# A change to a kernel

A Trainium2 kernel in raw Bass. Each change is traced through the code before it is run; then its result is given, and at the end why.

## The inputs

From the reference program:

~~~python
kernel_name = 'mk_xattn_ffn_d1_seqx_r4_6466b8'
~~~

The reference program's inputs, by name, type and shape:

~~~text
x: float32 [16, 128, 512]
ctx_2048: float32 [16, 128, 512]
L0_xattn_Wq: float32 [512, 512]
L0_xattn_Wk: float32 [128, 512]
L0_xattn_Wv: float32 [128, 512]
L0_xattn_Wfc: float32 [512, 512]
L0_xattn_bfc: float32 [512]
L0_ffn_w_gating: float32 [2, 512, 2048]
L0_ffn_w_linear: float32 [2048, 512]
~~~

## The kernel

This version passes the check below. Parts that the changes do not touch are left out, as marked.

~~~python
from contextlib import ExitStack
import concourse.bass as bass
from concourse import mybir
F32 = mybir.dt.float32
F32R = mybir.dt.float32r
F16 = mybir.dt.float16
BF16 = mybir.dt.bfloat16
FP8 = mybir.dt.float8e4
ALU = mybir.AluOpType
ACT = mybir.ActivationFunctionType
AX_X = mybir.AxisListType.X
P = 128
D = 512
KT = D // P
BATCHES = 16
SEQ = 128
NB = 4
TOK = NB * SEQ
BLOCKS = BATCHES // NB
HEADS, GROUPS, HD = 32, 8, 16
HPG = HEADS // GROUPS
PAIRS = GROUPS // 2
HIDDEN = 2048
HT = HIDDEN // P
EPS = 1e-5
FP8_MAX = 240.0
NEG, ONE, QUARTER = -1.0, 1.0, HD ** -0.5
TILES = NB * GROUPS
LAG = 3
PBUF = LAG + 1
VPARTS = 3
VW = VPARTS * HD + 1
UHEADS = 2 * HPG
USES = HEADS // UHEADS
CHUNK = 1024
MAX_ROWS = 4
SROWS = 96
W_KV, W_Q, W_FC, W_GATE, W_LIN = 0, 1, 3, 5, 5 + HT
CHUNKS = W_LIN + HT // 2
W_EARLY = 8
LIN_PIECES = [(0, 3), (3, 6), (6, 9), (9, 11), (11, 13), (13, 16), (0, 0), (0, 0)]
SLOTS = TILES + LAG + 1
K_MOVES = PAIRS * 2 * 3
Q_MOVES = PAIRS * 3
SCORES_BESIDE = {5: [(0, 0), (0, 1)], 6: [(0, 2), (0, 3)], 7: [(0, 4), (0, 5)], 8: [(0, 6), (0, 7)],
                 10: [(1, 0)], 11: [(1, 1)], 12: [(1, 2)], 13: [(1, 3)], 14: [(1, 4)], 15: [(1, 5)]}
SCORES_IN_SLOT = {0: (1, 6), 1: (1, 7)}
SCORES_IN_SLOT.update({2 + s: (2, s) for s in range(GROUPS)})
SCORES_IN_SLOT.update({11 + s: (3, s) for s in range(GROUPS)})
MAX_BESIDE = 10
MAX_IN_SLOT = {2: 1, 11: 2, 20: 3}
CONTEXT_IN_SLOT = {20: 0, 22: 1, 24: 2, 26: 3}
STATS_IN_SLOT = {21: 0, 23: 1, 25: 2, 27: 3}
K_SLOT = TILES + 1
def xattn_ffn_kernel(nc, x_d, ctx_d, w_d, bfc_d, out_d):
    ctx = ExitStack()
    with ctx:
        def sb(name, shape, dt):
            return ctx.enter_context(nc.sbuf_tensor(name, shape, dt))
        def shared(first, second):
            with ExitStack() as inner:
                a = [inner.enter_context(nc.sbuf_tensor(*s)) for s in first]
            b = [ctx.enter_context(nc.sbuf_tensor(*s)) for s in second]
            return a + b
        def sem(name):
            return ctx.enter_context(nc.semaphore(name))
# ... lines 67 to 71 left out
        wlin8 = sb("wlin8", [P, HT, D], FP8)
        bias = sb("bias", [P, D], F32)
        ident = sb("ident", [P, P], F32)
        max_sel = sb("max_sel", [P, 2, P], F32)
        half_neg = sb("half_neg", [P, NB], F32)
        stage, act8 = shared([("stage", [P, 2, CHUNK], F32)], [("act8", [P, HT, TOK], FP8)])
        xin = sb("xin", [P, NB, D], F32)
        x1 = sb("x1", [P, NB, D], F32)
        xn2 = sb("xn2", [P, D], F32)
        cin = sb("cin", [P, KT, TOK], F32)
        cq = sb("cq", [P, 2, KT, TOK], F32R)
        xT, p32, phi, plo = shared(
            [("xT", [P, 2, KT, TOK], F32R)],
            [("p32", [P, PBUF, TOK], F32), ("phi", [P, PBUF, TOK], F16), ("plo", [P, PBUF, TOK], F16)])
        khl = sb("khl", [P, 2, TOK], F32R)
        xn, qs = shared([("xn", [P, NB, D], F32)], [("qs", [P, PAIRS, HPG, TOK], F32R)])
        ks = sb("ks", [P, PAIRS, 2, TOK], F32R)
        vt = sb("vt", [P, NB, GROUPS, VW], BF16)
        vhalf, vsum, vrest, gate, ff, prod = shared(
            [("vhalf", [P, NB, P], F32), ("vsum", [P, NB, P], F32), ("vrest", [P, NB, P], F32)],
            [("gate", [P, 2, TOK], BF16), ("ff", [P, 2, TOK], BF16), ("prod", [P, 2, TOK], BF16)])
        mx = sb("mx", [P, 2, PAIRS, HPG], F32)
        mneg = sb("mneg", [P, P], F32R)
        mrow = sb("mrow", [64, 2, P], F32R)
# ... lines 96 to 98 left out
        aoT = sb("aoT", [P, 2, KT, P], F32R)
        x2T = sb("x2T", [P, KT, TOK], FP8)
        y = sb("y", [P, D], BF16)
        bn1 = sb("bn1", [P, NB, 6], F32)
# ... lines 103 to 109 left out
        bank = [ctx.enter_context(nc.psum_tensor(f"bank{i}", [P, D], F32)) for i in range(8)]
        A, T, O, G = bank[0:2], bank[2:4], bank[4:6], bank[6:8]
        x_in = [sem(f"x_in{b}") for b in range(NB)]
        x1_in = [sem(f"x1_in{b}") for b in range(NB)]
        c_in = sem("c_in")
        w_in = [sem(f"w_in{i}") for i in range(2)]
        b_in = sem("b_in")
        k_stacked = sem("k_stacked")
        q_stacked = sem("q_stacked")
        m_stacked = [sem(f"m_stacked{i}") for i in range(2)]
        stored = [sem(f"stored{b}") for b in range(NB)]
        zeroed = sem("zeroed")
        filled = sem("filled")
        consts = sem("consts")
        w_hi = sem("w_hi")
        w_used = sem("w_used")
        sel_in = sem("sel_in")
        c_hi, c_lo = sem("c_hi"), sem("c_lo")
        stat1, mv1_ok, var1_ok, rstd1_ok, xn_ok = (
            sem("stat1"), sem("mv1_ok"), sem("var1_ok"), sem("rstd1_ok"), sem("xn_ok"))
        xT_done, xT_hi, xT_lo = sem("xT_done"), sem("xT_hi"), sem("xT_lo")
        k_done, k_hi, k_lo = sem("k_done"), sem("k_hi"), sem("k_lo")
        v_done, v_half, v_sum, v_hi, v_rest, v_mid, v_ok = (
            sem("v_done"), sem("v_half"), sem("v_sum"), sem("v_hi"), sem("v_rest"), sem("v_mid"), sem("v_ok"))
        q_done, q_hi, q_lo = sem("q_done"), sem("q_hi"), sem("q_lo")
        xb_ok = sem("xb_ok")
        s_done, max_ok, mhi_ok, mneg_ok, mT_done, mrow_ok = (
# ... lines 137 to 147 left out
        def tok(b):
            return slice(b * SEQ, (b + 1) * SEQ)
        def is_first(t):
            return isinstance(t, int) and t == 0
        block = ctx.enter_context(nc.Block())
        @block.sync
        def _(sp):
            def load_chunk(c):
                if c >= 2:
                    sp.wait_ge(w_used, c - 1)
                sp.dma_start(stage[:, c % 2, :], w_d[c]).then_inc(w_in[c % 2], 16)
            def stack_k(t):
                sp.wait_ge(k_lo, t + 1)
                if is_first(t):
                    sp.wait_ge(zeroed, 1)
                for pair in range(PAIRS):
                    for par in range(2):
                        for slot, part in enumerate((0, 0, 1)):
                            src, dst = 32 * pair + HD * par, 32 * slot + HD * par
                            sp.dma_start(ks[dst:dst + HD, pair, par, :].bitcast(F32),
                                         khl[src:src + HD, part, :].bitcast(F32)).then_inc(k_stacked, 16)
            def stack_q(t, js):
                sp.wait_ge(q_lo, HPG * t + js.stop)
                for pair in range(PAIRS):
                    for slot, part in enumerate((0, 1, 0)):
                        sp.dma_start(qs[32 * slot:32 * slot + 32, pair, js, :].bitcast(F32),
                                     cq[32 * pair:32 * pair + 32, part, js, :].bitcast(F32)).then_inc(q_stacked, 16)
            def stack_max(t, i):
                sp.wait_ge(mrow_ok, NB * t + i + 1)
                n = PAIRS * HPG
                for r in range(MAX_ROWS):
                    sp.dma_start(qs[SROWS + r:SROWS + r + 1, :, :, tok(i)].rearrange("o a j k -> o (a j) k").bitcast(F32),
                                 mrow[r * n:(r + 1) * n, i % 2, :].bitcast(F32)).then_inc(m_stacked[i % 2], 16)
            def store(f, i):
                sp.wait_ge(out_ok, NB * f + i + 1)
                sp.dma_start(out_d[f, i], x1[:, i, :]).then_inc(stored[i], 16)
            def next_input(t, i):
                sp.wait_ge(xn_ok, NB * t + i + 1)
                sp.dma_start(xin[:, i, :], x_d[t + 1, i]).then_inc(x_in[i], 16)
            def residual_input(t, i):
                if not is_first(t):
                    sp.wait_ge(stored[i], 16 * t)
                sp.dma_start(x1[:, i, :], x_d[t, i]).then_inc(x1_in[i], 16)
            def moves(t, last):
                first = is_first(t)
                stack_k(t)
                if first:
                    stack_q(t, slice(0, HPG // 2))
                    stack_q(t, slice(HPG // 2, HPG))
                    for c in range(W_FC, W_EARLY):
                        load_chunk(c)
                else:
                    stack_q(t, slice(0, HPG))
                if not last:
                    sp.wait_ge(c_lo, KT * (t + 1))
                    sp.dma_start(cin[:, :, :], ctx_d[t + 1]).then_inc(c_in, 16)
                    for b in range(NB):
                        next_input(t, b)
                stack_max(t, 0)
                for n in range(SLOTS):
                    i, g = divmod(n, GROUPS)
                    if first and W_EARLY + n < CHUNKS:
                        load_chunk(W_EARLY + n)
                    if n - 1 in MAX_IN_SLOT:
                        stack_max(t, MAX_IN_SLOT[n - 1])
                    if g == 0 and i and not first:
                        store(t - 1, i - 1)
                    if g == 2 and 1 <= i < NB:
                        residual_input(t, i - 1)
                residual_input(t, NB - 1)
            for b in range(2):
                sp.dma_start(xin[:, b, :], x_d[0, b]).then_inc(x_in[b], 16)
            load_chunk(W_KV)
            sp.dma_start(cin[:, :, :], ctx_d[0]).then_inc(c_in, 16)
            for b in range(2, NB):
                sp.dma_start(xin[:, b, :], x_d[0, b]).then_inc(x_in[b], 16)
            load_chunk(W_Q)
            sp.dma_start(bias[:, :], bfc_d.partition_broadcast(P)).then_inc(b_in, 16)
            load_chunk(W_Q + 1)
            moves(0, False)
            with sp.Fori(1, BLOCKS - 1) as t:
# ... lines 229 to 232 left out
            for i in range(NB):
                sp.wait_ge(stored[i], 16 * BLOCKS)
        @block.tensor
        def _(pe):
            def three(out, a, b, first, last):
                pe.matmul(out, a[1], b[0], start=first, stop=False)
                pe.matmul(out, a[0], b[1], start=False, stop=False)
                return pe.matmul(out, a[0], b[0], start=False, stop=last)
            def project_k(t):
                if is_first(t):
                    pe.wait_ge(w_used, W_KV + 1)
                else:
                    pe.wait_ge(phi_ok, TILES * t)
                for k in range(KT):
                    pe.wait_ge(c_lo, KT * t + k + 1)
                    mm = three(T[0][:, :], [wk[:, p, k, :] for p in range(2)], [cq[:, p, k, :] for p in range(2)],
                               k == 0, k == KT - 1)
                mm.then_inc(k_done, 1)
            def project_v(t):
                if not is_first(t):
                    pe.wait_ge(orec_ok, NB * USES * t)
                for b in range(NB):
                    out = O[b // 2][:, 2 * P * (b % 2):2 * P * (b % 2) + 2 * P]
                    for k in range(KT):
                        for part in (1, 0):
                            mm = pe.matmul(out, cq[:, part, k, tok(b)], wv[:, k, :, :].rearrange("p a n -> p (a n)"),
                                           start=k == 0 and part == 1, stop=k == KT - 1 and part == 0)
                    if b % 2:
                        mm.then_inc(v_done, 1)
            def turn_x(t, b):
                pe.wait_ge(xn_ok, NB * t + b + 1)
                if b == 0 and not is_first(t):
                    pe.wait_ge(mrow_ok, NB * t)
                if b >= 2:
                    pe.wait_ge(xT_lo, NB * t + b - 1)
                if is_first(t) and b == 0:
                    pe.wait_ge(consts, 1)
                for k in range(KT):
                    mm = pe.transpose(A[b % 2][:, k * P:(k + 1) * P], xn[:, b, k * P:(k + 1) * P], ident[:, :])
                mm.then_inc(xT_done, 1)
            def project_q(t, j):
                if j == 0:
                    pe.wait_ge(xT_lo, NB * t + NB)
                    if is_first(t):
                        pe.wait_ge(w_used, W_Q + 2)
                if j >= 2:
                    pe.wait_ge(q_lo, HPG * t + j - 1)
                for k in range(KT):
                    mm = three(A[j % 2][:, :], [wq[:, p, k, j * P:(j + 1) * P] for p in range(2)],
                               [xT[:, p, k, :] for p in range(2)], k == 0, k == KT - 1)
                mm.then_inc(q_done, 1)
            def scores(t, i, s):
                pair, j0 = s // 2, 2 * (s % 2)
                n = GROUPS * i + s
                if n == 0:
                    pe.wait_ge(k_stacked, 16 * K_MOVES * (t + 1))
                    pe.wait_ge(q_stacked, 16 * Q_MOVES * (t + 2))
                if n >= 2:
                    pe.wait_ge(max_ok, TILES * t + n - 1)
                if i and s == 1:
                    pe.wait_ge(mrow_ok, NB * t + i)
                for j in range(2):
                    mm = pe.matmul(A[(s + 1) % 2][:, 2 * SEQ * j:2 * SEQ * (j + 1)], qs[0:SROWS, pair, j0 + j, tok(i)],
                                   ks[0:SROWS, pair, :, tok(i)], start=True, stop=True)
                mm.then_inc(s_done, 1)
            def turn_max(t, i):
                pe.wait_ge(mneg_ok, NB * t + i + 1)
                pe.transpose(A[0][:, 0:P], mneg[:, :].bitcast(F32), ident[:, :]).then_inc(mT_done, 1)
            def scores_t(t, n):
                i, g = divmod(n, GROUPS)
                if g == 0:
                    pe.wait_ge(m_stacked[i % 2], 16 * MAX_ROWS * (NB // 2 * t + i // 2 + 1))
                    if is_first(t) and i == 0:
                        pe.wait_ge(sel_in, 1)
                if n >= 2:
                    pe.wait_ge(phi_ok, TILES * t + n - 1)
                pe.matmul(T[n % 2][:, :], ks[0:SROWS + MAX_ROWS, g // 2, g % 2, tok(i)],
                          qs[0:SROWS + MAX_ROWS, g // 2, :, tok(i)], start=True, stop=True).then_inc(st_done, 1)
            def weigh_values(t, n):
                i, g = divmod(n, GROUPS)
# ... lines 313 to 324 left out
            def turn_out(t, i):
                pe.wait_ge(ao_ok, USES * (NB * t + i + 1))
                if i:
                    pe.wait_ge(x2T_ok, NB * t + i)
                elif not is_first(t):
                    pe.wait_ge(ff_ok, HT * t)
                for k in range(KT):
                    mm = pe.transpose(G[1][:, k * P:(k + 1) * P], ao[:, k * P:(k + 1) * P], ident[:, :])
                mm.then_inc(aoT_done, 1)
            def project_out(t, i, lo=0, hi=KT):
                if lo == 0:
                    pe.wait_ge(aoT_lo, NB * t + i + 1)
                    if is_first(t) and i == 0:
                        pe.wait_ge(w_used, W_FC + 2)
                for k in range(lo, hi):
                    mm = three(G[1][:, :], [aoT[:, p, k, :] for p in range(2)], [wfc[:, p, k, :] for p in range(2)],
                               k == 0, k == KT - 1)
                if hi == KT:
                    mm.then_inc(fc_done, 1)
            def turn_x2(t, i):
                pe.wait_ge(xn2_ok, NB * t + i + 1)
                for k in range(KT):
                    mm = pe.transpose(G[1][:, k * P:(k + 1) * P], xn2[:, k * P:(k + 1) * P], ident[:, :])
                mm.then_inc(x2T_done, 1)
            turn = pe.alloc_register("turn")
            def in_register(value):
                if isinstance(value, int):
                    return value
                pe.reg_mov(turn, value)
                return turn
            def up(f, u):
                count = in_register(HT * f + u if u else NB * (f + 1))
                pe.wait_ge(w_used, W_LIN)
                pe.wait_ge(gate_ok if u else x2T_ok, count)
                for k in range(KT):
                    mm = pe.matmul(G[0][:, :], wgate8[:, u, k, 0, :], x2T[:, k, :], start=k == 0, stop=k == KT - 1)
# ... lines 361 to 367 left out
            def down(f, i, lo, hi):
                if lo == hi:
                    return
                if lo == 0:
                    count = in_register(NB * f + i if i else HT * (f + 1))
                    pe.wait_ge(w_used, CHUNKS)
                    pe.wait_ge(y_ok if i else act_ok, count)
                for h in range(lo, hi):
                    mm = pe.matmul(G[0][:, :], act8[:, h, tok(i)], wlin8[:, h, :], start=h == 0, stop=h == HT - 1)
                if hi == HT:
                    mm.then_inc(lin_done, 1)
            def step(t, last):
                first = is_first(t)
                if first:
                    turn_x(t, 0)
                turn_x(t, 1)
                if first:
                    project_k(t)
                else:
                    turn_out(t - 1, NB - 1)
                turn_x(t, 2)
                project_v(t)
                turn_x(t, 3)
                if not first:
                    project_out(t - 1, NB - 1)
                project_q(t, 0)
                if not first:
                    turn_x2(t - 1, NB - 1)
                for j in range(1, HPG):
                    project_q(t, j)
                for u in range(HT):
                    if not first:
                        up(t - 1, u)
                    if u == MAX_BESIDE:
                        turn_max(t, 0)
                    for i, s in SCORES_BESIDE.get(u, []):
                        scores(t, i, s)
                for n in range(SLOTS):
                    i, g = divmod(n, GROUPS)
                    if n < TILES:
                        scores_t(t, n)
                    if not first and n < TILES:
                        down(t - 1, i, *LIN_PIECES[g])
                    if n in MAX_IN_SLOT:
                        turn_max(t, MAX_IN_SLOT[n])
                    if n in SCORES_IN_SLOT:
                        scores(t, *SCORES_IN_SLOT[n])
                    if 0 <= n - LAG < TILES:
                        weigh_values(t, n - LAG)
                    if g == 4 and 1 <= i < NB:
                        turn_out(t, i - 1)
                    if g == 6 and 1 <= i < NB:
                        project_out(t, i - 1, 0, KT // 2)
                    if g == 7 and 1 <= i < NB:
                        project_out(t, i - 1, KT // 2, KT)
                    if g == 3 and i >= 2:
                        turn_x2(t, i - 2)
                    if n == K_SLOT and not last:
                        project_k(t + 1)
                if not last:
                    turn_x(t + 1, 0)
# ... lines 429 to 441 left out
        def _(act):
            def weight_hi(c, pairs):
                act.wait_ge(w_in[c % 2], 16 * (c // 2 + 1))
                for dst, src in pairs:
                    ins = act.copy(dst, src)
                ins.then_inc(w_hi, 1)
            def context_hi(t, k):
                if k == 0:
                    act.wait_ge(c_in, 16 * (t + 1))
                    if not is_first(t):
                        act.wait_ge(q_stacked, 16 * Q_MOVES * (t + 1))
                act.copy(cq[:, 0, k, :], cin[:, k, :]).then_inc(c_hi, 1)
            def values_half(t):
                for h in range(2):
                    act.wait_ge(v_done, 2 * t + h + 1)
                    act.copy(vhalf[:, 2 * h:2 * h + 2, :],
                             O[h][:, :].rearrange("p (b a n) -> p b a n", b=2, a=2)[:, :, 1, :]).then_inc(v_half, 1)
            def values_hi(t):
                act.wait_ge(v_sum, 2 * t + 2)
                act.copy(vt[:, :, :, 0:HD], vsum[:, :, :].rearrange("p b (g d) -> p b g d", g=GROUPS)).then_inc(v_hi, 1)
            def values_mid(t):
                act.wait_ge(v_rest, t + 1)
                act.copy(vt[:, :, :, HD:2 * HD],
                         vrest[:, :, :].rearrange("p b (g d) -> p b g d", g=GROUPS)).then_inc(v_mid, 1)
            def xT_high(t, b):
                act.wait_ge(xT_done, NB * t + b + 1)
                if b == 0 and not is_first(t):
                    act.wait_ge(pv_done, TILES * t)
                act.copy(xT[:, 0, :, tok(b)], A[b % 2][:, :].rearrange("p (k n) -> p k n", k=KT)).then_inc(xT_hi, 1)
            def keys_hi(t):
                act.wait_ge(k_done, t + 1)
                if not is_first(t):
                    act.wait_ge(k_stacked, 16 * K_MOVES * t)
                act.copy(khl[:, 0, :], T[0][:, :]).then_inc(k_hi, 1)
            def queries_hi(t, j):
                act.wait_ge(q_done, HPG * t + j + 1)
                act.copy(cq[:, 0, j, :], A[j % 2][:, :]).then_inc(q_hi, 1)
            def max_rows(t, i):
                act.wait_ge(mT_done, NB * t + i + 1)
                act.copy(mrow[:, i % 2, :], A[0][0:64, 0:P]).then_inc(mrow_ok, 1)
            def weights(t, n):
                act.wait_ge(st_done, TILES * t + n + 1)
                if n >= PBUF:
                    act.wait_ge(plo_ok, TILES * t + n - PBUF + 1)
                act.activation(p32[:, n % PBUF, :], T[n % 2][:, :], ACT.Exp, scale=QUARTER).then_inc(p32_ok, 1)
                if n >= PBUF:
                    act.wait_ge(pv_done, TILES * t + n - PBUF + 1)
                act.activation(phi[:, n % PBUF, :], T[n % 2][:, :], ACT.Exp, scale=QUARTER).then_inc(phi_ok, 1)
            def out_hi(t, i):
                act.wait_ge(aoT_done, NB * t + i + 1)
                act.copy(aoT[:, 0, :, :], G[1][:, :].rearrange("p (k n) -> p k n", k=KT)).then_inc(aoT_hi, 1)
            def x2_out(t, i):
                act.wait_ge(consts, 1)
                act.wait_ge(x2T_done, NB * t + i + 1)
                act.activation(x2T[:, :, tok(i)], G[1][:, :].rearrange("p (k n) -> p k n", k=KT), ACT.Copy,
                               saturate=False).then_inc(x2T_ok, 1)
            def up_out(f, u):
                act.wait_ge(gate_done, HT * f + u + 1)
                if u >= 2:
                    act.wait_ge(prod_ok, HT * f + u - 1)
                if u == 0:
                    act.wait_ge(v_ok, f + 2 if not (isinstance(f, int) and f == BLOCKS - 1) else BLOCKS)
                act.copy(gate[:, u % 2, :], G[0][:, :]).then_inc(gate_ok, 1)
                act.wait_ge(ff_done, HT * f + u + 1)
                act.copy(ff[:, u % 2, :], G[1][:, :]).then_inc(ff_ok, 1)
                act.wait_ge(gate_ok, HT * f + u + 1)
                act.activation(gate[:, u % 2, :], gate[:, u % 2, :], ACT.Gelu_apprx_tanh).then_inc(gelu_ok, 1)
            def down_out(f, i):
                act.wait_ge(lin_done, NB * f + i + 1)
                if i:
                    act.wait_ge(out_ok, NB * f + i)
                act.copy(y[:, :], G[0][:, :]).then_inc(y_ok, 1)
            def select_rows():
                act.wait_ge(consts, 1)
                act.wait_ge(zeroed, 1)
                for pair in range(PAIRS):
                    for b in range(NB):
                        ins = act.copy(ks[SROWS:P, pair, :, tok(b)], max_sel[SROWS:P, :, :])
                ins.then_inc(sel_in, 1)
            def square_hi(c, w, h):
                weight_hi(c, [(w[:, 0, 2 * h:2 * h + 2, :], stage[:, c % 2, :].rearrange("p (k n) -> p k n", k=2))])
            def step(t, last):
                first = is_first(t)
                if first:
                    for k in range(KT):
                        context_hi(t, k)
                if first:
                    xT_high(t, 0)
                    xT_high(t, 1)
                    square_hi(W_Q, wq, 0)
                    square_hi(W_Q + 1, wq, 1)
                    keys_hi(t)
                else:
                    xT_high(t, 1)
                    out_hi(t - 1, NB - 1)
                xT_high(t, 2)
                values_half(t)
                xT_high(t, 3)
                values_hi(t)
                values_mid(t)
                if first:
                    select_rows()
                queries_hi(t, 0)
                if not first:
                    x2_out(t - 1, NB - 1)
                for j in range(1, HPG):
                    queries_hi(t, j)
                if first:
                    square_hi(W_FC, wfc, 0)
                    square_hi(W_FC + 1, wfc, 1)
                for u in range(HT):
                    if not first:
                        up_out(t - 1, u)
                    if u == MAX_BESIDE:
                        max_rows(t, 0)
                for n in range(SLOTS):
                    i, g = divmod(n, GROUPS)
                    if n in MAX_IN_SLOT:
                        max_rows(t, MAX_IN_SLOT[n])
                    if n < TILES:
                        weights(t, n)
                    if g == 6 and not first:
                        down_out(t - 1, i)
                    if g == 4 and 1 <= i < NB:
                        out_hi(t, i - 1)
                    if g == 3 and i >= 2:
                        x2_out(t, i - 2)
                    if n in CONTEXT_IN_SLOT and not last:
                        context_hi(t + 1, CONTEXT_IN_SLOT[n])
                    if n == K_SLOT and not last:
                        keys_hi(t + 1)
                if not last:
                    xT_high(t + 1, 0)
# ... lines 575 to 589 left out
        def _(dve):
            def low(dst, src, high):
                return dve.tensor_tensor(dst, src, high.bitcast(F32), ALU.subtract)
            def weight_lo(c, triples):
                dve.wait_ge(w_hi, c + 1)
                for dst, src, high in triples:
                    ins = low(dst, src, high)
                ins.then_inc(w_used, 1)
            def square_lo(c, w, h):
                rows = slice(2 * h, 2 * h + 2)
                weight_lo(c, [(w[:, 1, rows, :], stage[:, c % 2, :].rearrange("p (k n) -> p k n", k=2), w[:, 0, rows, :])])
            def weight_fp8(c):
                dve.wait_ge(w_in[c % 2], 16 * (c // 2 + 1))
                if c < W_LIN:
                    dst = wgate8[:, c - W_GATE, :, :, :].rearrange("p k a n -> p (k a n)")
                else:
                    h = 2 * (c - W_LIN)
                    dst = wlin8[:, h:h + 2, :].rearrange("p h n -> p (h n)")
                dve.tensor_scalar(dst, stage[:, c % 2, :], FP8_MAX, -FP8_MAX, ALU.min, ALU.max,
                                  saturate=False).then_inc(w_used, 1)
            def chunk(c):
                if c < W_GATE:
                    square_lo(c, wfc, c - W_FC)
                else:
                    weight_fp8(c)
            def context_lo(t, k):
                dve.wait_ge(c_hi, KT * t + k + 1)
                low(cq[:, 1, k, :], cin[:, k, :], cq[:, 0, k, :]).then_inc(c_lo, 1)
            turn = dve.alloc_register("turn")
            def norm_stats(t, b):
                count = NB * t + b + 1
                dve.wait_ge(x_in[b], 16 * (t + 1))
                dve.bn_stats(bn1[:, b, :], xin[:, b, :]).then_inc(stat1, 1)
                if not isinstance(count, int):
                    dve.reg_mov(turn, count)
                    count = turn
                dve.wait_ge(consts, 1)
                dve.wait_ge(stat1, count)
                dve.bn_aggr(mv1[:, b, :], bn1[:, b, :]).then_inc(mv1_ok, 1)
                dve.wait_ge(mv1_ok, count)
                dve.tensor_scalar(var1[:, b:b + 1], mv1[:, b, 1:2], EPS, None, ALU.add).then_inc(var1_ok, 1)
            def norm_apply(t, b):
                dve.wait_ge(rstd1_ok, NB * t + b + 1)
                if b == 0 and not is_first(t):
                    dve.wait_ge(st_done, TILES * t)
                dve.tensor_scalar(xn[:, b, :], xin[:, b, :], mv1[:, b, 0:1], rstd1[:, b:b + 1],
                                  ALU.subtract, ALU.mult).then_inc(xn_ok, 1)
            def keys_lo(t):
                dve.wait_ge(k_hi, t + 1)
                low(khl[:, 1, :], T[0][:, :], khl[:, 0, :]).then_inc(k_lo, 1)
            def values_sum(t):
                for h in range(2):
                    dve.wait_ge(v_half, 2 * t + h + 1)
                    dve.tensor_tensor(vsum[:, 2 * h:2 * h + 2, :],
                                      O[h][:, :].rearrange("p (b a n) -> p b a n", b=2, a=2)[:, :, 0, :],
                                      vhalf[:, 2 * h:2 * h + 2, :], ALU.add).then_inc(v_sum, 1)
            def xT_low(t, b):
                dve.wait_ge(xT_hi, NB * t + b + 1)
                low(xT[:, 1, :, tok(b)], A[b % 2][:, :].rearrange("p (k n) -> p k n", k=KT),
                    xT[:, 0, :, tok(b)]).then_inc(xT_lo, 1)
            def queries_lo(t, j):
                dve.wait_ge(q_hi, HPG * t + j + 1)
                low(cq[:, 1, j, :], A[j % 2][:, :], cq[:, 0, j, :]).then_inc(q_lo, 1)
            def maxima(t, i, s):
                pair, j0 = s // 2, 2 * (s % 2)
                dve.wait_ge(s_done, TILES * t + GROUPS * i + s + 1)
                dve.tensor_reduce(mx[:, :, pair, j0:j0 + 2].rearrange("p a j -> p j a"),
                                  A[(s + 1) % 2][:, :].rearrange("p (j a k) -> p j a k", j=2, a=2),
                                  AX_X, ALU.max).then_inc(max_ok, 1)
            def negated(t, i):
                flat = mx[:, :, :, :].rearrange("p a r j -> p (a r j)")
                dve.wait_ge(max_ok, TILES * t + GROUPS * (i + 1))
                dve.tensor_scalar(mneg[:, 0:HEADS], flat, NEG, None, ALU.mult).then_inc(mhi_ok, 1)
                dve.wait_ge(mhi_ok, NB * t + i + 1)
                dve.scalar_tensor_tensor(mneg[:, HEADS:2 * HEADS], flat, NEG, mneg[:, 0:HEADS].bitcast(F32),
                                         ALU.mult, ALU.subtract).then_inc(mneg_ok, 1)
            def sums(t, m):
                b = m % 2
                o = O[b][:, 0:UHEADS * VW].rearrange("p (h c) -> p h c", h=UHEADS)
                dve.wait_ge(pv_done, TILES * t + 2 * m + 2)
                dve.tensor_reduce(osum[:, b, :].rearrange("p (h d) -> p h d", h=UHEADS),
                                  o[:, :, 0:VPARTS * HD].rearrange("p h (a d) -> p h d a", a=VPARTS),
                                  AX_X, ALU.add).then_inc(osum_ok, 1)
                dve.reciprocal(orec[:, b, :].rearrange("p (h o) -> p h o", o=1), o[:, :, VW - 1:VW]).then_inc(orec_ok, 1)
            def divide(t, m):
                i, u = divmod(m, USES)
                b = m % 2
                if u == 0 and not (is_first(t) and i == 0):
                    dve.wait_ge(aoT_done, NB * t + i)
                dve.wait_ge(orec_ok, NB * USES * t + m + 1)
                dve.tensor_tensor(ao[:, u * P:(u + 1) * P].rearrange("p (h d) -> p h d", h=UHEADS),
                                  osum[:, b, :].rearrange("p (h d) -> p h d", h=UHEADS),
                                  orec[:, b, :].rearrange("p (h o) -> p h o", o=1).broadcast_to([P, UHEADS, HD]),
                                  ALU.mult).then_inc(ao_ok, 1)
            def out_lo(t, i):
                dve.wait_ge(aoT_hi, NB * t + i + 1)
                low(aoT[:, 1, :, :], G[1][:, :].rearrange("p (k n) -> p k n", k=KT), aoT[:, 0, :, :]).then_inc(aoT_lo, 1)
            def residual(t, i):
                dve.wait_ge(fc_done, NB * t + i + 1)
                dve.wait_ge(xb_ok, NB * t + i + 1)
                dve.tensor_tensor(x1[:, i, :], x1[:, i, :], G[1][:, :], ALU.add).then_inc(x1_ok, 1)
                dve.wait_ge(x1_ok, NB * t + i + 1)
                dve.bn_stats(bn2[:, :], x1[:, i, :]).then_inc(stat2, 1)
                dve.wait_ge(consts, 1)
                dve.wait_ge(stat2, NB * t + i + 1)
                dve.bn_aggr(mv2[:, :], bn2[:, :]).then_inc(mv2_ok, 1)
                dve.wait_ge(mv2_ok, NB * t + i + 1)
                dve.tensor_scalar(var2[:, :], mv2[:, 1:2], EPS, None, ALU.add).then_inc(var2_ok, 1)
            def norm2_apply(t, i):
                dve.wait_ge(rstd2_ok, NB * t + i + 1)
                dve.tensor_scalar(xn2[:, :], x1[:, i, :], mv2[:, 0:1], rstd2[:, 0:1],
                                  ALU.subtract, ALU.mult).then_inc(xn2_ok, 1)
            def product(f, u):
                dve.wait_ge(gelu_ok, HT * f + u + 1)
                if u >= 2:
                    dve.wait_ge(act_ok, HT * f + u - 1)
                dve.tensor_tensor(prod[:, u % 2, :], gate[:, u % 2, :], ff[:, u % 2, :], ALU.mult).then_inc(prod_ok, 1)
            def act_fp8(f, u):
                dve.wait_ge(w_used, CHUNKS)
                dve.wait_ge(prod_ok, HT * f + u + 1)
                dve.tensor_scalar(act8[:, u, :], prod[:, u % 2, :], FP8_MAX, -FP8_MAX, ALU.min, ALU.max,
                                  saturate=False).then_inc(act_ok, 1)
            def finish(f, i):
                dve.wait_ge(y_ok, NB * f + i + 1)
                dve.tensor_tensor(x1[:, i, :], x1[:, i, :], y[:, :], ALU.add).then_inc(out_ok, 1)
            def step(t, last):
                first = is_first(t)
                if first:
                    for b in range(2):
                        norm_stats(t, b)
                    for b in range(2):
                        norm_apply(t, b)
                    keys_values_lo()
                    for k in range(KT):
                        context_lo(t, k)
                    for b in range(2, NB):
                        norm_stats(t, b)
                    for b in range(2, NB):
# ... lines 728 to 732 left out
                    keys_lo(t)
                else:
                    xT_low(t, 1)
                    out_lo(t - 1, NB - 1)
                xT_low(t, 2)
                values_sum(t)
                xT_low(t, 3)
                if not first:
                    residual(t - 1, NB - 1)
                    queries_lo(t, 0)
                    norm2_apply(t - 1, NB - 1)
                else:
                    queries_lo(t, 0)
                for j in range(1, HPG):
                    queries_lo(t, j)
                if first:
                    for c in range(W_FC, W_EARLY):
                        chunk(c)
                for u in range(HT):
                    if not first:
                        product(t - 1, u)
                        if u:
                            act_fp8(t - 1, u - 1)
                    for i, s in SCORES_BESIDE.get(u, []):
                        maxima(t, i, s)
                        if s == GROUPS - 1:
                            negated(t, i)
                if not first:
                    act_fp8(t - 1, HT - 1)
                for n in range(SLOTS):
                    i, g = divmod(n, GROUPS)
                    m, odd = divmod(n - LAG - 2, 2)
                    dividing = not odd and 0 <= m < NB * USES
                    if dividing:
                        sums(t, m)
                    if n in SCORES_IN_SLOT:
                        b, s = SCORES_IN_SLOT[n]
                        maxima(t, b, s)
                    if dividing:
                        divide(t, m)
                    if n in SCORES_IN_SLOT and s == GROUPS - 1:
                        negated(t, b)
                    if first and W_EARLY + n < CHUNKS:
                        chunk(W_EARLY + n)
                    if g == 7 and not first:
                        finish(t - 1, i)
                    if g == 5 and 1 <= i < NB:
                        out_lo(t, i - 1)
                    if g == 0 and i >= 2:
                        residual(t, i - 2)
                    if g == 2 and i >= 2:
                        norm2_apply(t, i - 2)
                    if not last:
                        if n in STATS_IN_SLOT:
                            norm_stats(t + 1, STATS_IN_SLOT[n])
                        if n in CONTEXT_IN_SLOT:
                            context_lo(t + 1, CONTEXT_IN_SLOT[n])
                        if n >= TILES:
                            norm_apply(t + 1, n - TILES)
                        if n == K_SLOT + 1:
                            keys_lo(t + 1)
# ... lines 794 to 797 left out
            def keys_values_lo():
                weight_lo(W_KV, [(wk[:, 1, :, :], kv[0], wk[:, 0, :, :]), (wv[:, :, 1, :], kv[1], wv[:, :, 0, :])])
# ... lines 800 to 815 left out
        def _(pool):
            def rstd(dst, var, n):
                return pool.tensor_tensor(dst, var, half_neg[:, 0:n], ALU.pow)
            def norm_rstd(t, b):
                pool.wait_ge(var1_ok, NB * t + b + 1)
                rstd(rstd1[:, b:b + 1], var1[:, b:b + 1], 1).then_inc(rstd1_ok, 1)
            def norm2_rstd(t, i):
                pool.wait_ge(var2_ok, NB * t + i + 1)
                rstd(rstd2[:, :], var2[:, :], 1).then_inc(rstd2_ok, 1)
            def values_rest(t):
                rest = vrest[:, :, :].rearrange("p b (g d) -> p b g d", g=GROUPS)
                pool.wait_ge(v_hi, t + 1)
                pool.tensor_tensor(rest, vsum[:, :, :].rearrange("p b (g d) -> p b g d", g=GROUPS),
                                   vt[:, :, :, 0:HD], ALU.subtract).then_inc(v_rest, 1)
            def values_low(t):
                rest = vrest[:, :, :].rearrange("p b (g d) -> p b g d", g=GROUPS)
                pool.wait_ge(v_mid, t + 1)
                pool.tensor_tensor(vt[:, :, :, 2 * HD:3 * HD], rest, vt[:, :, :, HD:2 * HD],
                                   ALU.subtract).then_inc(v_ok, 1)
            def weights_lo(t, n):
                pool.wait_ge(phi_ok, TILES * t + n + 1)
                pool.tensor_tensor(plo[:, n % PBUF, :], p32[:, n % PBUF, :], phi[:, n % PBUF, :],
                                   ALU.subtract).then_inc(plo_ok, 1)
            def add_bias(t, i):
                pool.wait_ge(x1_in[i], 16 * (t + 1))
                pool.tensor_tensor(x1[:, i, :], x1[:, i, :], bias[:, :], ALU.add).then_inc(xb_ok, 1)
            def step(t, last):
                first = is_first(t)
                if first:
                    for b in range(NB):
                        norm_rstd(t, b)
                values_rest(t)
                if not first:
                    norm2_rstd(t - 1, NB - 1)
                values_low(t)
                for n in range(SLOTS):
                    i, g = divmod(n, GROUPS)
                    if n < TILES:
                        weights_lo(t, n)
                    if g == 4 and 1 <= i < NB:
                        add_bias(t, i - 1)
                    if g == 0 and i >= 2:
                        norm2_rstd(t, i - 2)
                    if n in STATS_IN_SLOT and not last:
                        norm_rstd(t + 1, STATS_IN_SLOT[n])
                add_bias(t, NB - 1)
            pool.memset(ident[:, :], 0.0).then_inc(filled, 1)
            pool.memset(max_sel[:, :, :], 0.0).then_inc(filled, 1)
            pool.memset(mneg[:, :].bitcast(F32), 0.0)
            pool.memset(vt[:, :, :, VW - 1:VW], 1.0)
            pool.memset(half_neg[:, :], -0.5)
            pool.wait_ge(filled, 2)
            pool.affine_select(out=ident[:, :], in_=ident[:, :], compare_op=ALU.not_equal, fill=1.0, base=0,
                               pattern=[[-1, P]], channel_multiplier=1).then_inc(filled, 1)
            pool.wait_ge(filled, 3)
            rows = max_sel[SROWS:P, :, :]
            pool.affine_select(out=rows, in_=rows, compare_op=ALU.not_equal, fill=1.0, base=0,
                               pattern=[[-1, 2], [0, P]], channel_multiplier=1).then_inc(filled, 1)
            pool.wait_ge(filled, 4)
            pool.affine_select(out=rows, in_=rows, compare_op=ALU.not_equal, fill=1.0, base=-2,
                               pattern=[[-1, 2], [0, P]], channel_multiplier=1).then_inc(consts, 1)
            pool.wait_ge(consts, 1)
            pool.memset(ks[:, :, :, :].bitcast(F32), 0.0).then_inc(zeroed, 1)
            pool.wait_ge(b_in, 16)
            step(0, False)
            with pool.Fori(1, BLOCKS - 1) as t:
                step(t, False)
            step(BLOCKS - 1, True)
            norm2_rstd(BLOCKS - 1, NB - 1)
def kernel(**inputs):
    import numpy as np
    import concourse.bacc as bacc
    from concourse.bass_utils import run_bass_kernel_spmd
    def host(name):
        return np.asarray(inputs[name])
    x = host("x").reshape(BLOCKS, NB, SEQ, D)
    ctx = host("ctx_2048").reshape(BLOCKS, TOK, KT, P).transpose(0, 3, 2, 1)
    wk = host("L0_xattn_Wk").T.reshape(KT, P, P).transpose(1, 0, 2)
    wv = host("L0_xattn_Wv").T.reshape(KT, P, P).transpose(1, 0, 2)
# ... lines 895 to 908 left out
    args = [nc.dram_tensor(k, v.shape, mybir.dt.from_np(v.dtype), kind="ExternalInput").ap() for k, v in arrays.items()]
    out = nc.dram_tensor("out", (BLOCKS, NB, SEQ, D), F32, kind="ExternalOutput").ap()
# ... lines 911 to 914 left out
~~~

## The check

Each version is built for the chip and then run in the instruction-level simulator with its race detector on. The run must end, and the outputs must be finite and agree with the reference within bounds. A version can fail by a data race, a semaphore race, a deadlock, NaN or inf, wrong values, a read of memory that it has not written, or a refusal by the build. The simulator fills memory that was never written with NaN and refuses most reads of bytes that still belong to an earlier tile.

## Change 1, to the kernel above

~~~diff
--- before.py
+++ after.py
@@ -9,6 +9,7 @@
 ALU = mybir.AluOpType
 ACT = mybir.ActivationFunctionType
 AX_X = mybir.AxisListType.X
+AX_XY = mybir.AxisListType.XY
 P = 128
 D = 512
 KT = D // P
@@ -37,10 +38,9 @@
 SROWS = 96
 W_KV, W_Q, W_FC, W_GATE, W_LIN = 0, 1, 3, 5, 5 + HT
 CHUNKS = W_LIN + HT // 2
-W_EARLY = 8
 LIN_PIECES = [(0, 3), (3, 6), (6, 9), (9, 11), (11, 13), (13, 16), (0, 0), (0, 0)]
 SLOTS = TILES + LAG + 1
-K_MOVES = PAIRS * 2 * 3
+K_MOVES = PAIRS * 3
 Q_MOVES = PAIRS * 3
 SCORES_BESIDE = {5: [(0, 0), (0, 1)], 6: [(0, 2), (0, 3)], 7: [(0, 4), (0, 5)], 8: [(0, 6), (0, 7)],
                  10: [(1, 0)], 11: [(1, 1)], 12: [(1, 2)], 13: [(1, 3)], 14: [(1, 4)], 15: [(1, 5)]}
@@ -78,12 +78,12 @@
         xin = sb("xin", [P, NB, D], F32)
         x1 = sb("x1", [P, NB, D], F32)
         xn2 = sb("xn2", [P, D], F32)
-        cin = sb("cin", [P, KT, TOK], F32)
+        cin, khl = shared([("cin", [P, KT, TOK], F32)], [("khl", [P, 2, 2, TOK], F32R)])
         cq = sb("cq", [P, 2, KT, TOK], F32R)
         xT, p32, phi, plo = shared(
             [("xT", [P, 2, KT, TOK], F32R)],
             [("p32", [P, PBUF, TOK], F32), ("phi", [P, PBUF, TOK], F16), ("plo", [P, PBUF, TOK], F16)])
-        khl = sb("khl", [P, 2, TOK], F32R)
+        parity = sb("parity", [P, 2], F32)
         xn, qs = shared([("xn", [P, NB, D], F32)], [("qs", [P, PAIRS, HPG, TOK], F32R)])
         ks = sb("ks", [P, PAIRS, 2, TOK], F32R)
         vt = sb("vt", [P, NB, GROUPS, VW], BF16)
@@ -118,7 +118,7 @@
         q_stacked = sem("q_stacked")
         m_stacked = [sem(f"m_stacked{i}") for i in range(2)]
         stored = [sem(f"stored{b}") for b in range(NB)]
-        zeroed = sem("zeroed")
+        parity_ok = sem("parity_ok")
         filled = sem("filled")
         consts = sem("consts")
         w_hi = sem("w_hi")
@@ -157,21 +157,17 @@
                     sp.wait_ge(w_used, c - 1)
                 sp.dma_start(stage[:, c % 2, :], w_d[c]).then_inc(w_in[c % 2], 16)
             def stack_k(t):
-                sp.wait_ge(k_lo, t + 1)
-                if is_first(t):
-                    sp.wait_ge(zeroed, 1)
+                sp.wait_ge(k_lo, 2 * (t + 1))
                 for pair in range(PAIRS):
-                    for par in range(2):
-                        for slot, part in enumerate((0, 0, 1)):
-                            src, dst = 32 * pair + HD * par, 32 * slot + HD * par
-                            sp.dma_start(ks[dst:dst + HD, pair, par, :].bitcast(F32),
-                                         khl[src:src + HD, part, :].bitcast(F32)).then_inc(k_stacked, 16)
-            def stack_q(t, js):
-                sp.wait_ge(q_lo, HPG * t + js.stop)
+                    for slot, part in enumerate((0, 0, 1)):
+                        sp.dma_start(ks[32 * slot:32 * slot + 32, pair, :, :].bitcast(F32),
+                                     khl[32 * pair:32 * pair + 32, part, :, :].bitcast(F32)).then_inc(k_stacked, 16)
+            def stack_q(t):
+                sp.wait_ge(q_lo, HPG * (t + 1))
                 for pair in range(PAIRS):
                     for slot, part in enumerate((0, 1, 0)):
-                        sp.dma_start(qs[32 * slot:32 * slot + 32, pair, js, :].bitcast(F32),
-                                     cq[32 * pair:32 * pair + 32, part, js, :].bitcast(F32)).then_inc(q_stacked, 16)
+                        sp.dma_start(qs[32 * slot:32 * slot + 32, pair, :, :].bitcast(F32),
+                                     cq[32 * pair:32 * pair + 32, part, :, :].bitcast(F32)).then_inc(q_stacked, 16)
             def stack_max(t, i):
                 sp.wait_ge(mrow_ok, NB * t + i + 1)
                 n = PAIRS * HPG
@@ -190,24 +186,21 @@
                 sp.dma_start(x1[:, i, :], x_d[t, i]).then_inc(x1_in[i], 16)
             def moves(t, last):
                 first = is_first(t)
+                if first:
+                    load_chunk(W_FC)
+                    load_chunk(W_FC + 1)
                 stack_k(t)
-                if first:
-                    stack_q(t, slice(0, HPG // 2))
-                    stack_q(t, slice(HPG // 2, HPG))
-                    for c in range(W_FC, W_EARLY):
-                        load_chunk(c)
-                else:
-                    stack_q(t, slice(0, HPG))
+                stack_q(t)
+                stack_max(t, 0)
                 if not last:
-                    sp.wait_ge(c_lo, KT * (t + 1))
+                    sp.wait_ge(k_stacked, 16 * K_MOVES * (t + 1))
                     sp.dma_start(cin[:, :, :], ctx_d[t + 1]).then_inc(c_in, 16)
                     for b in range(NB):
                         next_input(t, b)
-                stack_max(t, 0)
                 for n in range(SLOTS):
                     i, g = divmod(n, GROUPS)
-                    if first and W_EARLY + n < CHUNKS:
-                        load_chunk(W_EARLY + n)
+                    if first and W_GATE + n < CHUNKS:
+                        load_chunk(W_GATE + n)
                     if n - 1 in MAX_IN_SLOT:
                         stack_max(t, MAX_IN_SLOT[n - 1])
                     if g == 0 and i and not first:
@@ -286,7 +279,7 @@
                 n = GROUPS * i + s
                 if n == 0:
                     pe.wait_ge(k_stacked, 16 * K_MOVES * (t + 1))
-                    pe.wait_ge(q_stacked, 16 * Q_MOVES * (t + 2))
+                    pe.wait_ge(q_stacked, 16 * Q_MOVES * (t + 1))
                 if n >= 2:
                     pe.wait_ge(max_ok, TILES * t + n - 1)
                 if i and s == 1:
@@ -449,7 +442,7 @@
                 if k == 0:
                     act.wait_ge(c_in, 16 * (t + 1))
                     if not is_first(t):
-                        act.wait_ge(q_stacked, 16 * Q_MOVES * (t + 1))
+                        act.wait_ge(q_stacked, 16 * Q_MOVES * t)
                 act.copy(cq[:, 0, k, :], cin[:, k, :]).then_inc(c_hi, 1)
             def values_half(t):
                 for h in range(2):
@@ -470,9 +463,12 @@
                 act.copy(xT[:, 0, :, tok(b)], A[b % 2][:, :].rearrange("p (k n) -> p k n", k=KT)).then_inc(xT_hi, 1)
             def keys_hi(t):
                 act.wait_ge(k_done, t + 1)
+                if is_first(t):
+                    act.wait_ge(parity_ok, 1)
                 if not is_first(t):
                     act.wait_ge(k_stacked, 16 * K_MOVES * t)
-                act.copy(khl[:, 0, :], T[0][:, :]).then_inc(k_hi, 1)
+                for a in range(2):
+                    act.activation(khl[:, 0, a, :], T[0][:, :], ACT.Identity, scale=parity[:, a:a + 1]).then_inc(k_hi, 1)
             def queries_hi(t, j):
                 act.wait_ge(q_done, HPG * t + j + 1)
                 act.copy(cq[:, 0, j, :], A[j % 2][:, :]).then_inc(q_hi, 1)
@@ -513,7 +509,6 @@
                 act.copy(y[:, :], G[0][:, :]).then_inc(y_ok, 1)
             def select_rows():
                 act.wait_ge(consts, 1)
-                act.wait_ge(zeroed, 1)
                 for pair in range(PAIRS):
                     for b in range(NB):
                         ins = act.copy(ks[SROWS:P, pair, :, tok(b)], max_sel[SROWS:P, :, :])
@@ -635,8 +630,12 @@
                 dve.tensor_scalar(xn[:, b, :], xin[:, b, :], mv1[:, b, 0:1], rstd1[:, b:b + 1],
                                   ALU.subtract, ALU.mult).then_inc(xn_ok, 1)
             def keys_lo(t):
-                dve.wait_ge(k_hi, t + 1)
-                low(khl[:, 1, :], T[0][:, :], khl[:, 0, :]).then_inc(k_lo, 1)
+                if is_first(t):
+                    dve.wait_ge(parity_ok, 1)
+                for a in range(2):
+                    dve.wait_ge(k_hi, 2 * t + a + 1)
+                    dve.scalar_tensor_tensor(khl[:, 1, a, :], T[0][:, :], parity[:, a:a + 1], khl[:, 0, a, :].bitcast(F32),
+                                             ALU.mult, ALU.subtract).then_inc(k_lo, 1)
             def values_sum(t):
                 for h in range(2):
                     dve.wait_ge(v_half, 2 * t + h + 1)
@@ -715,6 +714,9 @@
             def step(t, last):
                 first = is_first(t)
                 if first:
+                    dve.wait_ge(consts, 1)
+                    dve.tensor_reduce(parity[:, :], ident[:, :].rearrange("p (k a d) -> p a k d", k=PAIRS, a=2),
+                                      AX_XY, ALU.add).then_inc(parity_ok, 1)
                     for b in range(2):
                         norm_stats(t, b)
                     for b in range(2):
@@ -745,9 +747,6 @@
                     queries_lo(t, 0)
                 for j in range(1, HPG):
                     queries_lo(t, j)
-                if first:
-                    for c in range(W_FC, W_EARLY):
-                        chunk(c)
                 for u in range(HT):
                     if not first:
                         product(t - 1, u)
@@ -762,6 +761,10 @@
                 for n in range(SLOTS):
                     i, g = divmod(n, GROUPS)
                     m, odd = divmod(n - LAG - 2, 2)
+                    if g == 5 and 1 <= i < NB:
+                        out_lo(t, i - 1)
+                    if g == 2 and i >= 2:
+                        norm2_apply(t, i - 2)
                     dividing = not odd and 0 <= m < NB * USES
                     if dividing:
                         sums(t, m)
@@ -772,16 +775,12 @@
                         divide(t, m)
                     if n in SCORES_IN_SLOT and s == GROUPS - 1:
                         negated(t, b)
-                    if first and W_EARLY + n < CHUNKS:
-                        chunk(W_EARLY + n)
+                    if first and W_FC + n < CHUNKS:
+                        chunk(W_FC + n)
                     if g == 7 and not first:
                         finish(t - 1, i)
-                    if g == 5 and 1 <= i < NB:
-                        out_lo(t, i - 1)
                     if g == 0 and i >= 2:
                         residual(t, i - 2)
-                    if g == 2 and i >= 2:
-                        norm2_apply(t, i - 2)
                     if not last:
                         if n in STATS_IN_SLOT:
                             norm_stats(t + 1, STATS_IN_SLOT[n])
@@ -875,7 +874,6 @@
             pool.affine_select(out=rows, in_=rows, compare_op=ALU.not_equal, fill=1.0, base=-2,
                                pattern=[[-1, 2], [0, P]], channel_multiplier=1).then_inc(consts, 1)
             pool.wait_ge(consts, 1)
-            pool.memset(ks[:, :, :, :].bitcast(F32), 0.0).then_inc(zeroed, 1)
             pool.wait_ge(b_in, 16)
             step(0, False)
             with pool.Fori(1, BLOCKS - 1) as t:
~~~

### Trace

1. Hunks in order.
 - `AX_XY` is added. `W_EARLY` goes. `K_MOVES` falls from 24 to 12.
 - `khl` becomes [P,2,2,TOK] over the bytes of `cin`. `parity` [P,2] is new.
 - `zeroed` becomes `parity_ok`.
 - `stack_k` issues 12 DMAs after `k_lo` >= 2(t+1). `stack_q` is unsplit.
 - `moves` loads chunks 3 and 4 first, runs `stack_max(t, 0)` earlier, gates `cin` on `k_stacked`, and loads chunk 5+n in slot n.
 - `scores` and `context_hi` get new `q_stacked` counts.
 - `keys_hi` is two activations on T[0]. `select_rows` loses a wait. `keys_lo` is two `scalar_tensor_tensor` on T[0].
 - DVE computes `parity`. Its early chunks move into the slots (chunk 3+n). `out_lo` and `norm2_apply` move to the top of a slot.
 - Pool loses the `ks` memset.

2. Are the aliased sizes and lifetimes sound? `cin` is 4*512*4 = 8192 B and `khl` is 2*2*512*4 = 8192 B, so the second fits exactly. The old separate 4096 B go and `parity` adds 8 B, so space shrinks. `keys_hi(t)` writes after `k_done`. `project_k` had waited for all four `c_lo`, so ACT and DVE have finished with `cin`. The next `cin` DMA waits `k_stacked` >= 192(t+1), when every DMA reading `khl` has landed. `k_lo`, waited earlier by SP, covers the DVE reads. For t=0 that is 192 and for t=1 it is 384. The last step loads no `cin`. Closed.

3. Does `ks` hold unwritten bytes without the memset? Slots 0, 1, 2 write rows 0-31, 32-63, 64-95 for each pair, both parities and all 512 tokens. `select_rows` writes rows 96-127 for every pair and b. Scores read 0:96 after `k_stacked`; `scores_t` reads 0:100 after `sel_in`. Both ranges are covered.

4. Is the mask right? `ident` viewed as (k=4, a=2, d=16) and summed over k and d gives 1 where (p//16)%2 == a. Partition 5 gives (1,0), partition 20 gives (0,1), partition 127 gives (0,1). The old moves put rows 16*par of each 32-row block into `ks[..., par, :]` and left zeros elsewhere. The products give the same layout. `consts` follows the `filled` >= 3 wait, so `ident` is complete. `parity_ok` guards both the ACT and DVE reads. The mask closes.

5. Operands. `ACT.Identity` takes a [128,1] scale, which the Trainium skill allows, and reads PSUM. `scalar_tensor_tensor` has one PSUM tensor, one SBUF tensor and an SBUF scalar, all starting at partition 0. The key DMA shapes are [32,2,512] on both sides, with partitions in dim 0. Nothing illegal appears.

6. `q_stacked`. Formerly step 0 gave 24 moves, hence t+2. Two half calls are now one: 12 per step. `scores` waits 192(t+1). `context_hi(t+1)` evaluates to 192(t+1), all of `stack_q(t)`. Both counts agree with the increments.

7. Can the chunk chain deadlock? SP loads chunk 3 after `w_used` >= 2 and chunk 4 after >= 3. The square low passes for chunks 1 and 2 fall in or near the left-out lines 728-732; they are not guessed at, and the unchanged `w_used` >= W_Q+2 wait of `project_q` needs them too. ACT then finds chunks 3 and 4 loaded before its u loop, so `max_rows(0)` and SP's `stack_max(0, 0)` proceed. In slot n SP waits `w_used` >= 4+n, which DVE reaches in slot n. DVE slot n needs chunk 3+n, loaded in SP slot n-2. At n=0: wait 4, chunk 3. At n=12: wait 16, chunk 15. At n=23: chunk 28, wait 27, reached by chunk 26. The last DVE chunk is 28 at n=25. `stack_max(1)` at SP slot 3 precedes PE slot 8, `stack_max(2)` at 12 precedes 16, and `stack_max(3)` at 21 precedes 24. No cycle.

8. Do the moved DVE calls block? `out_lo(0)` in slot 13 needs ACT slot 12, PE slot 12 and `ao_ok` 4, given by `divide` m=3 in slot 11. `out_lo(1)` in slot 21 needs `ao_ok` 8 from slot 19; `out_lo(2)` in slot 29 needs 12 from slot 27. `norm2_apply(0)` in slot 18 needs `residual(0)` in slot 16 and Pool slot 16. Their inputs come from earlier slots, so the order holds. `weigh_values` is partly left out.

9. Does removing `zeroed` drop another ordering? Its printed waits were in `stack_k` and `select_rows`. The latter keeps `consts` for `max_sel`, and no memset of `ks` remains to be ordered. Closed.

10. Are the T[0] accesses of the new key split ordered across engines? ACT issues `act.activation(khl[:, 0, a, :], T[0][:, :], ...)` for a=0 and a=1, each with `then_inc(k_hi, 1)`. DVE waits `k_hi` >= 2t+a+1. For t=0, a=0 that is 1, met when ACT's first activation completes. DVE may then read all of T[0] while ACT's second activation reads all of T[0]. No wait holds ACT's a=1 until `k_lo`, and none holds DVE's a=0 until `k_hi` = 2. At t=1 the first DVE wait is 3, at t=3 it is 7, each one short of ACT's second read.

11. Is read against read harmless? The bytes do not change, so a plain hazard rule is silent. The Trainium skill's PSUM page counts two engines reading one bank and quadrant at once as a collision: ScalarE read with VectorE read raised the error on every execute and returned wrong data. Both reads cover 128 partitions and the one 2 KiB bank. The old single `k_hi` put DVE after ACT's only read. The ACT/DVE PSUM pairs in `xT_low`, `queries_lo`, `values_sum` and `out_lo` likewise wait for ACT's one read of the bank.

12. Is the overlap likely? ACT's second activation has no wait between it and the first, and 512 columns take about 0.4 us or more. If DVE is already waiting in `keys_lo`, both reads run together. If DVE is late, they are still unordered. Later users of T[0] are safe: `scores_t(t, 0)` follows `m_stacked`, which follows SP's `k_lo` wait for both parts.

13. Weighing: aliasing, counts, mask, coverage and the chunk chain close. The one fault found is the unordered ACT and DVE read of bank T[0], first met in step 0's key split. The doubt is whether the checker counts two reads as a bank conflict. The forecast is a PSUM bank conflict reported as a data race.

Verdict before the run: it fails with a data race (chance of passing: 37 in 100).

### Result

The version failed with a data race.

~~~text
PsumBankConflict: PSUM bank conflict (core 0): DVE READ(bank2) and the earlier Activation READ(bank2) both use PSUM bank 2, partitions 0-31, and nothing orders them: the earlier instruction is Activation instruction #12 and engine DVE is only synchronized with Activation instructions through #11.
Prior Instruction I-3516 : ACT Activation out=[dt.float32r@khl_set+512:[[2048, 128], [1, 512]]] in=[dt.float32@bank2_set:[[512, 128], [1, 512]], 0, dt.float32@parity_set+1:[[2, 128], [1, 1]], 0] func=ActivationFunctionType.Identity  update:S[k_hi]++1
Current Instruction I-4744 : DVE TensorScalarPtr wait:S[k_hi]>=1 out=[dt.float32r@khl_set+1024:[[2048, 128], [1, 512]]] in=[dt.float32@bank2_set:[[512, 128], [1, 512]], dt.float32@parity_set:[[2, 128], [1, 1]], dt.float32@khl_set:[[2048, 128], [1, 512]]] op0=AluOpType.mult reverse0=False op1=AluOpType.subtract reverse1=False apply_transpose=False is_tensor_scalar_addr=False is_scalar_tensor_tensor=True is_tensor_tensor_scan=False negate_second_output=False  update:S[k_lo]++1
~~~

## Trying a fix

Step 10 already found this fault. Activation #12 is the a=1 read of `bank2`, which is `T[0]`, scaled by `parity_set+1`. The DVE a=0 read waits only `k_hi` >= 1, covering Activation #11. Both DVE passes must wait for both `k_hi` increments of their step.

~~~diff
--- before.py
+++ after.py
@@ -634,5 +634,5 @@
                     dve.wait_ge(parity_ok, 1)
                 for a in range(2):
-                    dve.wait_ge(k_hi, 2 * t + a + 1)
+                    dve.wait_ge(k_hi, 2 * t + 2)
                     dve.scalar_tensor_tensor(khl[:, 1, a, :], T[0][:, :], parity[:, a:a + 1], khl[:, 0, a, :].bitcast(F32),
                                              ALU.mult, ALU.subtract).then_inc(k_lo, 1)
~~~

The DVE key passes now start after both ACT reads of `T[0]`, in every step. ACT needs nothing from `keys_lo` between its two activations, so the longer wait closes no cycle. The next `k_hi` increments follow `k_stacked`, which follows this wait through `k_lo`. No space total changes. The remaining risk is a second fault in the regrouped moves or the chunk chain, which rests partly on left-out lines; the printed counts agree. Chance of passing: 86 in 100.

The patched version passed the check.

The run confirms that waiting for both `k_hi` increments of the step removes the conflict and that no second fault shows in the simulator; the patched version was not run on a chip. It cures the fault. It gives up only the overlap of DVE's a=0 pass with ACT's second read, which was the collision itself. The a=1 wait, now for the same count, is redundant. The forecast notes that its view of the chunk chain rests partly on left-out lines.

## Why change 1 failed

The rule that decides the case is in the Trainium skill's PSUM page: ScalarE and VectorE may not access one bank and quadrant at once, reads against reads included. Before the change, ACT read the bank once and the single `k_hi` wait followed that read. On a chip an overlap would raise `PSUM_COLLISION` and mostly return wrong data. The second activation has no wait before it, so the two reads can overlap when DVE already stands at its wait in `keys_lo`; this was not run on a chip.

The trace in hindsight. Step 10 found the wait of 1 against two increments, and step 11 supplied the read-against-read rule; both hold. Recounted: 12 key moves and 192(t+1), `khl` at 8192 B, the chunk chain up to chunk 28 at n=25, `ao_ok` 4 from slot 11, and waits 1, 3 and 7 for t=0, 1 and 3. The first result settles step 13's doubt: the checker does count two reads of one bank as a conflict. The patched version keeps the aliasing, the removed memset and the moved chunk loads, so these pass in the simulator. Step 7 rested partly on left-out lines 728-732, and step 8 on the partly left-out `weigh_values`.

To carry over. When one engine's PSUM access is split into several that each increment the semaphore, check that every access of another engine to the same bank and quadrant is ordered before or after each of them, even if both engines only read. Where nothing makes the later parts wait for the other engine, as here, its first access has to be ordered after the last part; here a wait for the last increment does that.
